# A change to a kernel

A Trainium2 kernel in raw Bass. Each change is traced through the code before it is run; then its result is given, and at the end why.

## The inputs

From the reference program:

~~~python
kernel_name = 'mk_gnn_preln_d2_gnn_r64_96c50f'
~~~

The reference program's inputs, by name, type and shape:

~~~text
x: float32 [50000, 128]
src: int32 [12500]
dst: int32 [12500]
edge_attr_128: float32 [12500, 128]
edge_weight1: float32 [12500, 1]
L0_gnn_W_in: float32 [128, 128]
L0_gnn_b_in: float32 [128]
L0_gnn_Wq: float32 [2, 128, 128]
L0_gnn_bq: float32 [2, 128]
L0_gnn_Wk: float32 [2, 128, 128]
L0_gnn_bk: float32 [2, 128]
L0_gnn_Wv: float32 [2, 128, 128]
L0_gnn_bv: float32 [2, 128]
L0_gnn_We: float32 [2, 1, 128]
L0_gnn_Wskip: float32 [2, 128, 128]
L0_gnn_bskip: float32 [2, 128]
L0_gnn_Wbeta: float32 [2, 384, 1]
L0_gnn_bn_gamma: float32 [2, 128]
L0_gnn_bn_beta: float32 [2, 128]
L1_gnn_u: float32 [64, 128]
L1_gnn_W1a: float32 [256, 256]
L1_gnn_b1a: float32 [256]
L1_gnn_W1b: float32 [256, 128]
L1_gnn_b1b: float32 [128]
L1_gnn_W2a: float32 [384, 256]
L1_gnn_b2a: float32 [256]
L1_gnn_W2b: float32 [256, 128]
L1_gnn_b2b: float32 [128]
~~~

## The kernel

This version passes the check below. Parts that the changes do not touch are left out, as marked.

~~~python
from collections import namedtuple
from contextlib import ExitStack, contextmanager
import concourse.bass as bass
from concourse import mybir
ALU = mybir.AluOpType
ACT = mybir.ActivationFunctionType
F32 = mybir.dt.float32
I32 = mybir.dt.int32
NODES, EDGES, D, HEADS, LAYERS = 50000, 12500, 128, 4, 2
HD = D // HEADS
TILE, TILES = 125, 4
CH = TILE * TILES
NCHUNK, ECHUNK = NODES // CH, EDGES // CH
# ... lines 14 to 21 left out
def made(k):
    return k + AHEAD + 1
def pipeline(eng, n, unroll, stages, peel=0):
    head = max(lag for lag, _ in stages) + peel
    turns = (n - head) // unroll
    def peeled(t):
        for lag, stage in stages:
            if 0 <= t - lag < n:
                stage(t - lag, (t - lag) % unroll, (t - lag) // unroll)
    for t in range(head):
        peeled(t)
    with eng.Fori(0, turns) as i:
        for s in range(unroll):
            for lag, stage in stages:
                d = head + s - lag
                stage(unroll * i + d, d % unroll, i + d // unroll)
    for t in range(head + unroll * turns, n + head - peel):
        peeled(t)
# ... lines 40 to 80 left out
def prepare(nc, a, w, scratch):
    with phase(nc, "prep") as ph, nc.Block() as block:
        loaded, ones_made, pool_made = ph.count("loaded"), ph.count("ones_made"), ph.count("pool_made")
# ... lines 84 to 101 left out
        psg = ph.ps("gate")
# ... lines 103 to 125 left out
                    load(t[:], a["L0_gnn_" + name].rearrange("l f -> f l"))
                load(beta3[:], a["L0_gnn_Wbeta"].rearrange("l (t f) o -> f l (t o)", t=3))
                load(ucol[:], a["L1_gnn_u"][0:1].rearrange("o f -> f o"))
                load(b2a[:], a["L1_gnn_b2a"].rearrange("(h f) -> f h", h=2))
                load(w.b1a[:], a["L1_gnn_b1a"].rearrange("(h f) -> f h", h=2))
                load(w.b1b[:], a["L1_gnn_b1b"].rearrange("(f o) -> f o", o=1))
            load(dsti[:], a["dst"].rearrange("(c p j) -> p c j", p=TILE, j=TILES))
            sp.wait_ge(pool_made, 1)
            c_last = ECHUNK - 1
            head = a["dst"][1:1 + c_last * CH]
            load(nxt[:, 0:c_last], head.rearrange("(c p j) -> p c j", p=TILE, j=TILES))
            tail = a["dst"][1 + c_last * CH:1 + c_last * CH + (TILE - 1) * TILES]
            load(nxt[0:TILE - 1, c_last], tail.rearrange("(p j) -> p j", j=TILES))
            load(nxt[TILE - 1:TILE, c_last, 0:TILES - 1], a["dst"][EDGES - TILES + 1:EDGES].rearrange("(o j) -> o j", o=1))
            sp.wait_ge(pool_made, 2)
            sp.dma_start(scratch.dst_pad[:, 0:1], minus1[:, 0:1]).then_inc(written, 16)
            sp.dma_start(scratch.dst_pad[:, EDGES + 1:EDGES + 2], minus1[:, 1:2]).then_inc(written, 16)
            sp.dma_start(scratch.dst_pad[:, 1:EDGES + 1], a["dst"].rearrange("(o e) -> o e", o=1)).then_inc(written, 16)
            sp.wait_ge(pool_made, 4)
            sp.dma_start(scratch.node_map.rearrange("(p n) w -> p (n w)", p=TILE), ident_map[:].rearrange("p n w -> p (n w)")).then_inc(written, 16)
            for c in range(ECHUNK):
                sp.dma_start(scratch.edge_row[c * CH:(c + 1) * CH].rearrange("(p j) w -> p (j w)", j=TILES),
                             edge_rows[:, c].rearrange("p j w -> p (j w)")).then_inc(written, 16)
            sp.wait_ge(dve_made, 99)
            sp.dma_start(scratch.end_index.rearrange("(c p j) -> p c j", p=TILE, j=TILES), endi[:]).then_inc(written, 16)
            sp.wait_ge(written, 16 * (5 + ECHUNK))
        all_loaded = 16 * len(n_loads)
        @block.gpsimd
        def _(pool):
            pool.memset(nxt[:], -1).then_inc(pool_made, 1)
            pool.memset(minus1[:], -1).then_inc(pool_made, 1)
            pool.iota(ident_map[:], [[1, NODES // TILE], [0, MAPW]], base=0, channel_multiplier=NODES // TILE).then_inc(pool_made, 1)
            pool.iota(edge_rows[:], [[CH, ECHUNK], [1, TILES], [0, MAPW]], base=NODES, channel_multiplier=TILES).then_inc(pool_made, 1)
            pool.memset(ones[:], 1.0).then_inc(ones_made, 1)
            pool.memset(w.ident[:], 0.0).then_inc(ones_made, 1)
# ... lines 161 to 167 stand in the diff
        def _(dve):
            n = 0
            def after(ins):
                nonlocal n
                n += 1
# ... lines 173 to 179 stand in the diff
                after(dve.tensor_tensor(gate_cols[:, l, 0:1], beta3[:, l, 0:1], beta3[:, l, 2:3], ALU.add))
                after(dve.tensor_tensor(gate_cols[:, l, 1:2], beta3[:, l, 1:2], beta3[:, l, 2:3], ALU.subtract))
                after(dve.tensor_scalar(w.gate_out[:, l], ones[:], gate_cols[:, l, 0:1], None, ALU.mult))
                after(dve.tensor_scalar(gate_x[:, l], ones[:], gate_cols[:, l, 1:2], None, ALU.mult))
            dve.wait_ge(pe_made, 1)
            after(dve.tensor_copy(wskipT[:].rearrange("p l f -> p (l f)"), ps[:, 0:LAYERS * D]))
            dve.wait_ge(pe_made, 2)
            after(dve.tensor_copy(w.gate_h[:].rearrange("p l f -> p (l f)"), psg[:, 0:LAYERS * D]))
            after(dve.tensor_copy(w.gate_b[:], psg[:, LAYERS * D:LAYERS * D + LAYERS]))
            after(dve.tensor_scalar(w.gate_bh[:], w.gate_b[:], 0.5, None, ALU.mult))
            after(dve.tensor_tensor(w.b2u[:], psg[:, 300:302], b2a[:], ALU.add))
            d, e = dsti[:].rearrange("p c j -> p (c j)"), nxt[:].rearrange("p c j -> p (c j)")
            after(dve.tensor_tensor(f1[:], d, e, ALU.not_equal))
            after(dve.scalar_tensor_tensor(out=f2[:], in0=d, scalar=float(-NOWHERE), in1=f1[:], op0=ALU.add, op1=ALU.mult))
            after(dve.tensor_scalar(endi[:].rearrange("p c j -> p (c j)"), f2[:], float(NOWHERE), None, ALU.add))
            dve.sem_inc(dve_made, 99 - n)
# ... lines 196 to 202 stand in the diff
            pe.wait_ge(dve_made, 4 * LAYERS + 1)
            for l in range(LAYERS):
                pe.matmul(psg[:, l * D:(l + 1) * D], wskipT[:, l], gate_x[:, l], start=True, stop=True)
                pe.matmul(psg[:, LAYERS * D + l:LAYERS * D + l + 1], gate_x[:, l], w.bskip[:, l:l + 1], start=True, stop=True)
            for h in range(2):
                last = pe.matmul(psg[:, 300 + h:301 + h], w2u[:, h * 128:(h + 1) * 128], ucol[:], start=True, stop=True)
            last.then_inc(pe_made, 1)
def norm_stats(dve, x, st, stats_made):
    for j in range(x.shape[1]):
        last = dve.bn_stats(st[:, j], x[:, j])
    last.then_inc(stats_made, 1)
def norm_aggr(dve, st, mv, stats_seen, aggr_made):
    dve.sem_inc(stats_seen, 1)
    for j in range(st.shape[1]):
        last = dve.bn_aggr(mv[:, j], st[:, j])
    last.then_inc(aggr_made, 1)
def norm_bias(dve, nb, mv, rstd, sem):
    dve.scalar_tensor_tensor(out=nb, in0=mv[:, :, 0], scalar=-1.0, in1=rstd, op0=ALU.mult, op1=ALU.mult).then_inc(sem, 1)
def norm_relu(act, xn, x, rstd, nb, sem):
    for j in range(x.shape[1]):
        last = act.activation(xn[:, j], x[:, j], ACT.Relu, bias=nb[:, j:j + 1], scale=rstd[:, j:j + 1])
    last.then_inc(sem, 1)
def to_T(pe, ps, rows, ident, sem):
    for j in range(TILES):
        last = pe.transpose(ps[:, j * TILE:(j + 1) * TILE], rows[:, j], ident[0:TILE, 0:TILE])
    last.then_inc(sem, 1)
def to_rows(pe, ps, t, ident, ordered, sem):
    for j in range(TILES):
        last = pe.transpose(ps[0:TILE, j * D:(j + 1) * D], tile_cols(t, j, ordered), ident[:])
    last.then_inc(sem, 1)
def dense_first(nc, a, w, scratch):
    U = 4
    with phase(nc, "first") as ph:
        x = ph.sb("x", [TILE, U, TILES, D])
        xn = ph.sb("xn", [TILE, 2, TILES, D])
# ... lines 238 to 252 left out
        names = "stats seen aggr eps rstd nb xn xT h0 w_in h1 xz sig y ystats".split()
        m = Group(**{n: ph.stage(n + "_made") for n in names})
        with nc.Block() as block:
# ... lines 256 to 272 left out
            def _(dve):
# ... lines 274 to 281 left out
                def bias(k, q, r):
# ... lines 283 to 285 left out
                def make_h1(k, q, r):
                    dve.wait_ge(m.w_in, made(k))
                    dve.wait_ge(m.xz, made(k - U))
                    dve.wait_ge(h1_stored[q], 16 * r + 16)
                    dve.tensor_scalar(h1[:, q], psW[q % 2][:, 0:CH], w.b_in[:, 0:1], 0.0, ALU.add, ALU.max).then_inc(m.h1, 1)
                def make_y(k, q, r):
                    dve.wait_ge(m.sig, made(k))
                    dve.wait_ge(m.ystats, made(k - U))
                    dve.wait_ge(y_stored[q], 16 * r + 16)
                    dve.scalar_tensor_tensor(out=y[:, q], in0=psX[q % 2][:, 0:CH], scalar=w.bskip[:, 0:1],
                                             in1=sig[:, q % 2], op0=ALU.add, op1=ALU.mult).then_inc(m.y, 1)
                def ystats(k, q, r):
                    dve.wait_ge(m.y, made(k))
                    dve.bn_stats(w.ystats[:, bass.ds(k * 6, 6)], y[:, q]).then_inc(m.ystats, 1)
                pipeline(dve, NCHUNK, U, [(1, bias), (0, stats), (4, make_h1), (0, aggr), (6, make_y), (7, ystats)])
            @block.gpsimd
            def _(pool):
                def make_rstd(k, q, r):
                    pool.wait_ge(m.aggr, made(k))
                    pool.wait_ge(m.xn, made(k - 2))
                    pool.tensor_tensor(ve[:, q % 2], mv[:, q % 2, :, 1], w.eps[0:TILE, 0:TILES], ALU.add).then_inc(m.eps, 1)
                    pool.wait_ge(m.eps, made(k))
                    pool.tensor_tensor(rstd[:, q % 2], ve[:, q % 2], w.power[0:TILE, 0:TILES], ALU.pow).then_inc(m.rstd, 1)
                pipeline(pool, NCHUNK, U, [(0, make_rstd)])
            @block.tensor
            def _(pe):
# ... lines 312 to 319 left out
                def skip(k, q, r):
# ... lines 321 to 323 left out
                    pe.matmul(psX[q % 2][:, 0:CH], w.Wskip[:, 0], h1[:, q], start=True, stop=True).then_inc(m.xz, 1)
                pipeline(pe, NCHUNK, U, [(0, turn), (1, first), (3, skip)])
            @block.scalar
            def _(act):
# ... lines 328 to 331 left out
                def make_h0(k, q, r):
                    act.wait_ge(m.xT, made(k))
                    act.wait_ge(m.w_in, made(k - 2))
                    act.activation(h0[:, q % 2], psT[q % 2][:, 0:CH], ACT.Identity).then_inc(m.h0, 1)
                def make_sig(k, q, r):
                    act.wait_ge(m.xz, made(k))
                    act.wait_ge(m.y, made(k - 2))
                    act.activation(sig[:, q % 2], psZ[q % 2][:, 0:CH], ACT.Sigmoid, bias=w.gate_b[:, 0:1]).then_inc(m.sig, 1)
                pipeline(act, NCHUNK, U, [(0, make_xn), (1, make_h0), (4, make_sig)])
def batch_norm_params(nc, w, l):
    with phase(nc, f"bn{l}") as ph, nc.Block() as block:
# ... lines 343 to 349 left out
        def _(dve):
# ... lines 351 to 356 left out
            after(dve.bn_aggr(agg[:, 0], w.ystats[:]))
            after(dve.bn_aggr(agg[:, 1], w.wends[:]))
            after(dve.bn_aggr(agg[:, 2], w.ends[:]))
            after(dve.tensor_tensor(sq[:], agg[:, :, 0], agg[:, :, 0], ALU.mult))
            after(dve.tensor_tensor(sq[:], sq[:], agg[:, :, 1], ALU.add))
            after(dve.tensor_tensor(tmp[:, 0:1], agg[:, 1, 0:1], agg[:, 2, 0:1], ALU.subtract))
            after(dve.scalar_tensor_tensor(out=tmp[:, 1:2], in0=tmp[:, 0:1], scalar=ratio, in1=agg[:, 0, 0:1], op0=ALU.mult, op1=ALU.add))
            after(dve.tensor_tensor(tmp[:, 2:3], sq[:, 2:3], sq[:, 1:2], ALU.subtract))
            after(dve.scalar_tensor_tensor(out=tmp[:, 3:4], in0=tmp[:, 2:3], scalar=ratio, in1=sq[:, 0:1], op0=ALU.mult, op1=ALU.add))
            after(dve.tensor_tensor(tmp[:, 4:5], tmp[:, 1:2], tmp[:, 1:2], ALU.mult))
# ... lines 367 to 369 left out
            after(dve.tensor_tensor(w.bn[:, 0:1], w.gamma[:, l:l + 1], rs[:, 1:2], ALU.mult))
            after(dve.tensor_tensor(tmp[:, 6:7], tmp[:, 1:2], w.bn[:, 0:1], ALU.mult))
            after(dve.tensor_tensor(w.bn[:, 1:2], w.beta[:, l:l + 1], tmp[:, 6:7], ALU.subtract))
        @block.gpsimd
        def _(pool):
            pool.wait_ge(done, 12)
            pool.tensor_tensor(rs[:, 1:2], rs[:, 0:1], w.power[:, 0:1], ALU.pow).then_inc(pool_done, 1)
def dense_second(nc, a, w, scratch):
    U = 4
    with phase(nc, "second") as ph:
# ... lines 380 to 392 left out
        m = Group(**{n: ph.stage(n + "_made") for n in "bn h2 turned rows xz sig y ystats".split()})
        with nc.Block() as block:
# ... lines 395 to 418 left out
            def _(act):
                def bn(k, q, r):
                    act.wait_ge(y_loaded[q], 16 * r + 16)
                    act.wait_ge(m.h2, made(k - 2))
                    act.activation(act1[:, q % 2], yin[:, q], ACT.Relu, bias=w.bn[:, 1:2], scale=w.bn[:, 0:1]).then_inc(m.bn, 1)
# ... lines 424 to 428 left out
                def make_sig(k, q, r):
                    act.wait_ge(m.xz, made(k))
                    act.wait_ge(m.y, made(k - 2))
                    act.activation(sig[:, q % 2], psZ[q % 2][:, 0:CH], ACT.Sigmoid, bias=w.gate_b[:, 1:2]).then_inc(m.sig, 1)
                pipeline(act, NCHUNK, U, [(0, bn), (2, make_rows), (2, make_sig)])
            @block.vector
            def _(dve):
                def make_h2(k, q, r):
# ... lines 437 to 439 left out
                    dve.wait_ge(m.xz, made(k - U))
                    dve.tensor_tensor(h2[:, q], act1[:, q % 2], hin[:, q], ALU.add).then_inc(m.h2, 1)
                def make_y(k, q, r):
                    dve.wait_ge(m.sig, made(k))
                    dve.wait_ge(m.ystats, made(k - U))
                    dve.wait_ge(y_stored[q], 16 * r + 16)
                    dve.scalar_tensor_tensor(out=y[:, q], in0=psX[q % 2][:, 0:CH], scalar=w.bskip[:, 1:2],
                                             in1=sig[:, q % 2], op0=ALU.add, op1=ALU.mult).then_inc(m.y, 1)
                def ystats(k, q, r):
                    dve.wait_ge(m.y, made(k))
                    dve.bn_stats(w.ystats[:, bass.ds(k * 6, 6)], y[:, q]).then_inc(m.ystats, 1)
                pipeline(dve, NCHUNK, U, [(0, make_h2), (3, make_y), (4, ystats)])
            @block.tensor
            def _(pe):
# ... lines 454 to 457 left out
                def skip(k, q, r):
                    pe.wait_ge(m.y, made(k - 2))
                    pe.matmul(psZ[q % 2][:, 0:CH], w.gate_h[:, 1], h2[:, q], start=True, stop=True)
                    pe.matmul(psX[q % 2][:, 0:CH], w.Wskip[:, 1], h2[:, q], start=True, stop=True).then_inc(m.xz, 1)
                pipeline(pe, NCHUNK, U, [(0, turn), (0, skip)])
def dense_last(nc, a, w, scratch, out):
    U = 8
    with phase(nc, "last") as ph:
# ... lines 466 to 487 left out
        names = "bn h3 turned x1 x1b stats seen aggr eps rstd nb xn xT g hidden hid0 hid1 o_ps o"
        m = Group(**{n: ph.stage(n + "_made") for n in names.split()})
        with nc.Block() as block:
# ... lines 491 to 520 left out
            def _(act):
                def bn(k, q, r):
# ... lines 523 to 525 left out
                    act.activation(act1[:, q % 2], yin[:, q4], ACT.Relu, bias=w.bn[:, 1:2], scale=w.bn[:, 0:1]).then_inc(m.bn, 1)
# ... lines 527 to 530 left out
                def make_g(k, q, r):
                    act.wait_ge(m.xT, made(k))
                    act.wait_ge(m.hidden, made(k - 2))
                    act.activation(g[:, q % 2], psT[:, 0:CH], ACT.Identity).then_inc(m.g, 1)
                def make_hid0(k, q, r):
                    act.wait_ge(m.hidden, made(k))
                    act.wait_ge(m.o_ps, made(k - 2))
                    act.activation(hid[:, q % 2, 0], psH[q % 2][0][:, 0:CH], ACT.Relu, bias=w.b2u[:, 0:1]).then_inc(m.hid0, 1)
                pipeline(act, NCHUNK, U, [(3, make_xn), (0, bn), (4, make_g), (6, make_hid0)])
            @block.gpsimd
            def _(pool):
                def make_rstd(k, q, r):
                    pool.wait_ge(m.aggr, made(k))
                    pool.wait_ge(m.xn, made(k - 2))
                    pool.tensor_tensor(ve[:, q % 2], mv[:, q % 2, :, 1], w.eps[0:TILE, 0:TILES], ALU.add).then_inc(m.eps, 1)
                    pool.wait_ge(m.eps, made(k))
                    pool.tensor_tensor(rstd[:, q % 2], ve[:, q % 2], w.power[0:TILE, 0:TILES], ALU.pow).then_inc(m.rstd, 1)
# ... lines 548 to 553 left out
            def _(dve):
# ... lines 555 to 576 left out
                def bias(k, q, r):
# ... lines 578 to 591 left out
                pipeline(dve, NCHUNK, U, [(3, bias), (0, make_h3), (2, make_x1), (8, make_o), (2, stats), (6, make_hid1), (2, aggr)])
# ... lines 593 to 635 left out
def edge_first(nc, a, w, scratch):
    U = 4
    N2 = 2 * TILES
    with phase(nc, "efirst") as ph:
# ... lines 640 to 651 left out
        cont = ph.sb("cont", [128, 2, CH])
# ... lines 653 to 665 left out
        names = "stats aggr_seen aggr eps rstd nb xn xT h0 w_in h1d h1s xz sig yw cont begun cnt rcnt ywn ywstats init"
        m = Group(**{n: ph.stage(n + "_made") for n in names.split()})
        per = 16 * 3 * TILES
        with nc.Block() as block:
# ... lines 670 to 703 left out
            def _(pool):
# ... lines 705 to 711 left out
                def make_rstd(k, q, r):
                    pool.wait_ge(m.aggr, made(k))
                    pool.wait_ge(m.xn, made(k - U))
                    pool.tensor_tensor(ve[:, q], mv[:, q, :, 1], w.eps[0:TILE, 0:N2], ALU.add).then_inc(m.eps, 1)
                    pool.wait_ge(m.eps, made(k))
                    pool.tensor_tensor(rstd[:, q], ve[:, q], w.power[0:TILE, 0:N2], ALU.pow).then_inc(m.rstd, 1)
                pipeline(pool, ECHUNK, U, [(0, fetch), (1, make_rstd)])
            @block.vector
            def _(dve):
                dve.memset(ones[:], 1.0)
                dve.memset(cnt[:, U - 1, CH - 1:CH], 0.0).then_inc(m.init, 1)
                dve.wait_ge(m.init, made(0))
# ... lines 724 to 731 left out
                def bias(k, q, r):
# ... lines 733 to 735 left out
                def make_h1(k, q, r):
                    dve.wait_ge(m.w_in, made(k))
                    dve.wait_ge(m.xz, made(k - U))
# ... lines 739 to 742 left out
                def make_cont(k, q, r):
                    dve.wait_ge(win_loaded[q], 16 * r + 16)
                    dve.wait_ge(m.ywn, made(k - 2))
                    dve.tensor_tensor(cont[:, q % 2], win[:, q, 2:CH + 2], win[:, q, 1:CH + 1], ALU.is_equal).then_inc(m.cont, 1)
                def count(k, q, r):
# ... lines 748 to 750 left out
                    dve.tensor_tensor_scan(cnt[:, q], begun[:], ones[:], cnt[:, (q - 1) % U, CH - 1:CH], ALU.mult, ALU.add).then_inc(m.cnt, 1)
# ... lines 752 to 754 left out
                def make_yw(k, q, r):
                    dve.wait_ge(m.sig, made(k))
                    dve.wait_ge(yw_stored[q], 16 * r + 16)
                    dve.scalar_tensor_tensor(out=yw[:, q], in0=psX[:, 0:CH], scalar=w.bskip[:, 0:1],
                                             in1=sig[:], op0=ALU.add, op1=ALU.mult).then_inc(m.yw, 1)
                    dve.wait_ge(m.yw, made(k))
                    dve.wait_ge(m.cont, made(k))
                    dve.wait_ge(m.ywstats, made(k - 1))
                    dve.scalar_tensor_tensor(out=ywn[:], in0=cont[:, q % 2], scalar=-1.0, in1=yw[:, q], op0=ALU.add, op1=ALU.mult).then_inc(m.ywn, 1)
                    dve.wait_ge(m.ywn, made(k))
                    dve.bn_stats(w.wends[:, bass.ds(k * 6, 6)], ywn[:]).then_inc(m.ywstats, 1)
                pipeline(dve, ECHUNK, U, [(1, bias), (0, stats), (0, aggr), (1, make_h1), (1, make_cont), (1, count), (1, make_yw)])
            @block.tensor
            def _(pe):
# ... lines 769 to 780 left out
                def skip(k, q, r):
# ... lines 782 to 784 left out
                    pe.matmul(psX[:, 0:CH], w.Wskip[:, 0], h1[:, q, 0], start=True, stop=True).then_inc(m.xz, 1)
                pipeline(pe, ECHUNK, U, [(0, turn), (0, first), (0, skip)])
            @block.scalar
            def _(act):
# ... lines 789 to 792 left out
                def make_h0(k, q, r):
                    act.wait_ge(m.xT, made(k))
                    act.wait_ge(m.w_in, made(k - 2))
                    act.activation(by_edge(h0[:, q % 2, 0]), by_tile(psT[0]), ACT.Identity)
                    act.activation(by_edge(h0[:, q % 2, 1]), by_tile(psT[1]), ACT.Identity).then_inc(m.h0, 1)
                def make_sig(k, q, r):
                    act.wait_ge(m.xz, made(k))
                    act.wait_ge(m.yw, made(k - 1))
                    act.activation(sig[:], psZ[:, 0:CH], ACT.Sigmoid, bias=w.gate_b[:, 0:1]).then_inc(m.sig, 1)
                pipeline(act, ECHUNK, U, [(0, make_xn), (0, make_h0), (0, make_sig)])
def map_sources(nc, a, scratch):
    U = 4
# ... lines 805 to 812 left out
        with nc.Block() as block:
            @block.sync
            def _(sp):
                ph.start(sp)
                def load(k, q, r):
                    hold(sp, ph.seen, taken, made(k - U))
                    sp.dma_start(si[:, q], index_slot(a["src"], k * CH)).then_inc(idx_loaded[q], 16)
                def store(k, q, r):
                    hold(sp, ph.seen, taken, made(k))
                    sp.dma_start(index_slot(scratch.src_row, k * CH), sr[:, q]).then_inc(stored[q], 16)
                pipeline(sp, ECHUNK, U, [(0, load), (2, store)])
                for q in range(U):
                    sp.wait_ge(stored[q], 16 + 16 * len(range(q, ECHUNK, U)))
            @block.gpsimd
            def _(pool):
                def fetch(k, q, r):
                    pool.wait_ge(idx_loaded[q], 16 * r + 16)
                    pool.wait_ge(taken, made(k - U))
                    gather(pool, ph.seen, rows[:, q], scratch.node_map, si[:, q], moved[q])
                pipeline(pool, ECHUNK, U, [(0, fetch)])
            @block.vector
            def _(dve):
                def take(k, q, r):
                    dve.wait_ge(moved[q], per * r + per)
                    dve.wait_ge(stored[q], 16 * r + 16)
                    dve.tensor_copy(sr[:, q], rows[:, q, :, 0]).then_inc(taken, 1)
                pipeline(dve, ECHUNK, U, [(0, take)])
def attention(nc, a, w, scratch, l):
    U = 4
    with phase(nc, f"att{l}") as ph:
        hd, hs = ph.sb("hd", [128, U, CH]), ph.sb("hs", [128, U, CH])
        ew = ph.sb("ew", [1, U, CH])
        win = ph.sb("win", [128, U, CH + 2], I32)
        qs, prod = ph.sb("qs", [128, 2, CH]), ph.sb("prod", [128, 2, CH])
        cont, apart = ph.sb("cont", [128, U, CH + 1]), ph.sb("apart", [128, 2, CH])
# ... lines 848 to 862 stand in the diff
            def _(sp):
                ph.start(sp)
                def load(k, q, r):
                    hold(sp, ph.seen, m.gated, made(k - U))
                    sp.dma_start(hd[:, q], cols_of(scratch.hdT, k * CH)).then_inc(in_loaded[q], 16)
                    sp.dma_start(hs[:, q], cols_of(scratch.hsT, k * CH)).then_inc(in_loaded[q], 16)
                    sp.dma_start(ew[:, q], a["edge_weight1"][bass.ds(k * CH, CH), :].rearrange("e o -> o e")).then_inc(in_loaded[q], 16)
                    hold(sp, ph.seen, m.cont, made(k - U))
                    sp.dma_start(win[:, q], edge_window(scratch, k * CH)).then_inc(in_loaded[q], 16)
                def store(k, q, r):
                    hold(sp, ph.seen, m.yn, made(k))
                    sp.dma_start(cols_of(scratch.ydT, k * CH), yn[:, q]).then_inc(yn_stored[q], 16)
                pipeline(sp, ECHUNK, U, [(0, load), (5, store)])
                for q in range(U):
                    sp.wait_ge(yn_stored[q], 16 + 16 * len(range(q, ECHUNK, U)))
            @block.tensor
            def _(pe):
                def qkv(k, q, r):
                    pe.wait_ge(in_loaded[q], 64 * r + 64)
                    pe.wait_ge(m.qs, made(k - 1))
                    pe.wait_ge(m.prod, made(k - 1))
                    pe.wait_ge(m.pv, made(k - 2))
                    pe.matmul(psQ[:, 0:CH], w.Wq[:, l], hd[:, q], start=True, stop=True)
                    pe.matmul(psK[:, 0:CH], w.Wk[:, l], hs[:, q], start=True, stop=False)
                    pe.matmul(psK[:, 0:CH], w.We[:, l], ew[:, q], start=False, stop=True)
                    pe.matmul(psV[q % 2][:, 0:CH], w.Wv[:, l], hs[:, q], start=True, stop=False)
                    pe.matmul(psV[q % 2][:, 0:CH], w.We[:, l], ew[:, q], start=False, stop=True).then_inc(m.qkv, 1)
                def score(k, q, r):
                    pe.wait_ge(m.prod, made(k))
                    pe.wait_ge(m.ex, made(k - 1))
                    pe.matmul(psA[:, 0:CH], w.heads[:], prod[:, q % 2], start=True, stop=True).then_inc(m.score, 1)
                def skip(k, q, r):
                    pe.wait_ge(m.dx, made(k - 1))
                    pe.wait_ge(m.th, made(k - 1))
                    pe.matmul(psX[:, 0:CH], w.Wskip[:, l], hd[:, q], start=True, stop=True)
                    pe.matmul(psZ[:, 0:CH], w.gate_h[:, l], hd[:, q], start=True, stop=False).then_inc(m.xz, 1)
# ... lines 899 to 919 stand in the diff
                    act.wait_ge(m.qkv, made(k))
                    act.wait_ge(m.prod, made(k - 2))
                    act.activation(qs[:, q % 2], psQ[:, 0:CH], ACT.Identity, bias=w.bq[:, l:l + 1]).then_inc(m.qs, 1)
                def exps(k, q, r):
                    act.wait_ge(m.ex, made(k))
                    act.wait_ge(m.num, made(k - 2))
                    act.activation(ee[:, q % 2].rearrange("p a e -> p (a e)"), ex[:, q % 2].rearrange("p a e -> p (a e)"), ACT.Exp).then_inc(m.ee, 1)
                def gate(k, q, r):
# ... lines 928 to 934 stand in the diff
                dve.memset(den[:, 1, CH - 1:CH], 0.0)
                dve.memset(num[:, 1, CH - 1:CH], 0.0).then_inc(m.init, 1)
                dve.wait_ge(m.init, made(0))
                def product(k, q, r):
                    s, p = q % 2, 1 - q % 2
                    dve.wait_ge(in_loaded[q], 64 * r + 64)
                    dve.tensor_tensor(cont[:, q], win[:, q, 1:CH + 2], win[:, q, 0:CH + 1], ALU.is_equal).then_inc(m.cont, 1)
                    dve.wait_ge(m.mx, made(k - 1))
                    dve.tensor_copy(mx[:, s, 0:1], mx[:, p, CH:CH + 1]).then_inc(m.mx0, 1)
                    dve.wait_ge(m.cont, made(k))
                    dve.tensor_scalar(apart[:, s], cont[:, q, 0:CH], -1.0, BIG, ALU.add, ALU.mult).then_inc(m.apart, 1)
                    dve.wait_ge(m.qs, made(k))
                    dve.wait_ge(m.score, made(k - 2))
                    dve.scalar_tensor_tensor(out=prod[:, s], in0=psK[:, 0:CH], scalar=w.bk[:, l:l + 1], in1=qs[:, s],
                                             op0=ALU.add, op1=ALU.mult).then_inc(m.prod, 1)
                def maximum(k, q, r):
                    s = q % 2
                    dve.wait_ge(m.score, made(k))
                    dve.wait_ge(m.apart, made(k))
                    dve.wait_ge(m.mx0, made(k))
                    dve.tensor_tensor_scan(mx[:, s, 1:CH + 1], apart[:, s], psA[:, 0:CH], mx[:, s, 0:1], ALU.add, ALU.max).then_inc(m.mx, 1)
                    dve.wait_ge(m.mx, made(k))
                    dve.wait_ge(m.ee, made(k - 2))
                    dve.tensor_tensor(ex[:, s, 1], psA[:, 0:CH], mx[:, s, 1:CH + 1], ALU.subtract)
                    dve.tensor_tensor(ex[:, s, 0], mx[:, s, 0:CH], mx[:, s, 1:CH + 1], ALU.subtract).then_inc(m.ex, 1)
                def sums(k, q, r):
                    s, p = q % 2, 1 - q % 2
                    dve.wait_ge(m.ee, made(k))
                    dve.scalar_tensor_tensor(out=keep[:, s], in0=ee[:, s, 0], scalar=1.0, in1=cont[:, q, 0:CH],
                                             op0=ALU.min, op1=ALU.mult).then_inc(m.keep, 1)
                    dve.scalar_tensor_tensor(out=pv[:, s], in0=psV[s][:, 0:CH], scalar=w.bv[:, l:l + 1], in1=ee[:, s, 1],
# ... lines 966 to 975 stand in the diff
                    dve.wait_ge(m.xz, made(k))
                    dve.wait_ge(m.o, made(k))
                    dve.scalar_tensor_tensor(out=dx[:, s], in0=psX[:, 0:CH], scalar=w.bskip[:, l:l + 1], in1=o[:, s],
                                             op0=ALU.add, op1=ALU.subtract).then_inc(m.dx, 1)
                    dve.wait_ge(m.th, made(k))
                    dve.wait_ge(m.dx, made(k))
                    dve.scalar_tensor_tensor(out=gx[:, s], in0=th[:, s], scalar=1.0, in1=dx[:, s], op0=ALU.add, op1=ALU.mult).then_inc(m.gx, 1)
                    dve.wait_ge(m.gx, made(k))
                    dve.scalar_tensor_tensor(out=y[:, s], in0=gx[:, s], scalar=0.5, in1=o[:, s], op0=ALU.mult, op1=ALU.add).then_inc(m.y, 1)
                    dve.wait_ge(m.y, made(k))
                    dve.wait_ge(yn_stored[q], 16 * r + 16)
                    dve.wait_ge(m.ystats, made(k - U))
# ... lines 988 to 994 stand in the diff
        yn, hd, yw = (ph.sb(n, [128, U, CH]) for n in ("yn", "hd", "yw"))
        xd = ph.sb("xd", [TILE, U, TILES, D])
        win = ph.sb("win", [128, U, CH + 2], I32)
        cont = ph.sb("cont", [128, U, CH])
        yb, act1, hn = (ph.sb(n, [128, U, CH]) for n in ("yb", "act1", "hn"))
        actw, hw, sig, yw2, ywn = (ph.sb(n, [128, U, CH]) for n in ("actw", "hw", "sig", "yw2", "ywn"))
        rows = ph.sb("rows", [TILE, U, TILES, D])
        psR = [ph.ps(f"psR{s}") for s in range(U)]
        psX = [ph.ps(f"psX{s}") for s in range(U)]
        psZ = [ph.ps(f"psZ{s}") for s in range(U)]
        in_loaded = ph.loaded("in_loaded", U)
        hn_stored, rows_stored = ph.stored("hn_stored", U), ph.stored("rows_stored", U)
        names = "cont yb bn hn turned rows bnw hw xz sig yw2 ywn ywstats init"
        m = Group(**{n: ph.stage(n + "_made") for n in names.split()})
        table = scratch.h2 if l == 0 else scratch.x1
        last_of_slot = m.ywstats if l == 0 else m.rows
        col = lambda k: (ECHUNK - 1) * CH - k * CH
        with nc.Block() as block:
            @block.sync
            def _(sp):
                ph.start(sp)
                def load(k, q, r):
                    hold(sp, ph.seen, last_of_slot, made(k - U))
                    hold(sp, ph.seen, m.hn, made(k - U))
                    sp.dma_start(yn[:, q], cols_of(scratch.ydT, col(k))).then_inc(in_loaded[q], 16)
                    sp.dma_start(hd[:, q], cols_of(scratch.hdT, col(k))).then_inc(in_loaded[q], 16)
                    sp.dma_start(win[:, q], edge_window(scratch, col(k))).then_inc(in_loaded[q], 16)
                    if l == 0:
                        sp.dma_start(yw[:, q], cols_of(scratch.ywT, col(k))).then_inc(in_loaded[q], 16)
                    else:
                        sp.dma_start(flat(xd, q), rows_of(scratch.xd, col(k))).then_inc(in_loaded[q], 16)
                def store(k, q, r):
                    hold(sp, ph.seen, m.hn, made(k))
                    sp.dma_start(cols_of(scratch.hdT, col(k)), hn[:, q]).then_inc(hn_stored[q], 16)
                    hold(sp, ph.seen, m.rows, made(k))
# ... lines 1030 to 1035 left out
            def _(dve):
                dve.memset(yb[:, U - 1, 0:1], 0.0).then_inc(m.init, 1)
                dve.wait_ge(m.init, made(0))
                def spread(k, q, r):
                    dve.wait_ge(in_loaded[q], 64 * r + 64)
                    dve.tensor_tensor(cont[:, q], win[:, q, 2:CH + 2], win[:, q, 1:CH + 1], ALU.is_equal).then_inc(m.cont, 1)
                    dve.wait_ge(m.cont, made(k))
                    dve.wait_ge(m.yb, made(k - 1))
                    dve.wait_ge(m.bn, made(k - U))
                    dve.tensor_tensor_scan(yb[:, q, ::-1], cont[:, q, ::-1], yn[:, q, ::-1], yb[:, 1 - q, 0:1],
                                           ALU.mult, ALU.subtract).then_inc(m.yb, 1)
                def make_h(k, q, r):
# ... lines 1048 to 1051 left out
                    if l == 0:
                        dve.wait_ge(m.bnw, made(k))
                        dve.wait_ge(m.xz, made(k - U))
# ... lines 1055 to 1059 left out
                def make_y(k, q, r):
                    dve.wait_ge(m.sig, made(k))
                    dve.scalar_tensor_tensor(out=yw2[:, q], in0=psX[q][:, 0:CH], scalar=w.bskip[:, 1:2],
                                             in1=sig[:, q], op0=ALU.add, op1=ALU.mult).then_inc(m.yw2, 1)
                    dve.wait_ge(m.yw2, made(k))
                    dve.scalar_tensor_tensor(out=ywn[:, q], in0=cont[:, q], scalar=-1.0, in1=yw2[:, q], op0=ALU.add, op1=ALU.mult).then_inc(m.ywn, 1)
# ... lines 1066 to 1069 left out
            def _(act):
                def bn(k, q, r):
                    act.wait_ge(m.yb, made(k))
                    act.wait_ge(m.hn, made(k - U))
                    act.activation(act1[:, q], yb[:, q], ACT.Relu, bias=w.bn[:, 1:2], scale=w.bn[:, 0:1]).then_inc(m.bn, 1)
                    if l == 0:
                        act.wait_ge(m.hw, made(k - U))
                        act.activation(actw[:, q], yw[:, q], ACT.Relu, bias=w.bn[:, 1:2], scale=w.bn[:, 0:1]).then_inc(m.bnw, 1)
                        act.wait_ge(m.xz, made(k))
                        act.wait_ge(m.yw2, made(k - U))
                        act.activation(sig[:, q], psZ[q][:, 0:CH], ACT.Sigmoid, bias=w.gate_b[:, 1:2]).then_inc(m.sig, 1)
# ... lines 1081 to 1085 left out
            def _(pe):
                def turn(k, q, r):
# ... lines 1088 to 1090 left out
                    if l == 0:
# ... lines 1092 to 1094 left out
                        pe.matmul(psX[q][:, 0:CH], w.Wskip[:, 1], hw[:, q], start=True, stop=True).then_inc(m.xz, 1)
                pipeline(pe, ECHUNK, U, [(0, turn)])
def edge_sources(nc, a, w, scratch):
    U = 4
    with phase(nc, "esrc") as ph:
# ... lines 1100 to 1107 left out
        with nc.Block() as block:
# ... lines 1109 to 1135 left out
            def _(act):
                def copy(k, q, r):
                    act.wait_ge(m.xT, made(k))
                    act.wait_ge(stored[q], 16 * r + 16)
                    act.activation(by_edge(hs[:, q]), by_tile(psT[q % 2]), ACT.Identity).then_inc(m.hs, 1)
                pipeline(act, ECHUNK, U, [(0, copy)])
def edge_last(nc, a, w, scratch, out):
    U = 4
    N2 = 2 * TILES
    with phase(nc, "elast") as ph:
# ... lines 1146 to 1157 left out
        cont = ph.sb("cont", [128, U, CH])
# ... lines 1159 to 1169 left out
        names = ("ends xb stats aggr_seen aggr eps rstd nb xn xT g eaT eT cont hid0 hid1 hidden psm msg tot mean "
                 "hidden2 hid20 hid21 o_ps o init")
        m = Group(**{n: ph.stage(n + "_made") for n in names.split()})
        per = 16 * TILES
        with nc.Block() as block:
# ... lines 1175 to 1191 left out
            def _(pool):
# ... lines 1193 to 1196 left out
                def make_rstd(k, q, r):
# ... lines 1198 to 1200 left out
                    pool.tensor_tensor(ve[:, s], mv[:, s, :, 1], w.eps[0:TILE, 0:N2], ALU.add).then_inc(m.eps, 1)
                    pool.wait_ge(m.eps, made(k))
                    pool.tensor_tensor(rstd[:, s], ve[:, s], w.power[0:TILE, 0:N2], ALU.pow).then_inc(m.rstd, 1)
# ... lines 1204 to 1219 left out
            def _(dve):
                dve.memset(tot[:, 1, CH - 1:CH], 0.0).then_inc(m.init, 1)
                dve.wait_ge(m.init, made(0))
# ... lines 1223 to 1227 left out
                def count(k, q, r):
                    dve.wait_ge(in_loaded[q], 48 * r + 48)
                    dve.tensor_tensor(cont[:, q], win[:, q, 1:CH + 1], win[:, q, 0:CH], ALU.is_equal).then_inc(m.cont, 1)
# ... lines 1231 to 1233 left out
                def bias(k, q, r):
# ... lines 1235 to 1241 left out
                def total(k, q, r):
# ... lines 1243 to 1245 left out
                    dve.tensor_tensor_scan(tot[:, s], cont[:, q], msg[:, s], tot[:, 1 - s, CH - 1:CH], ALU.mult, ALU.add).then_inc(m.tot, 1)
                    dve.wait_ge(m.tot, made(k))
                    dve.wait_ge(m.hidden2, made(k - 2))
                    dve.tensor_tensor(mean[:, s], tot[:, s], rcnt[:, q], ALU.mult).then_inc(m.mean, 1)
# ... lines 1250 to 1259 left out
                pipeline(dve, ECHUNK, U, [(1, bias), (2, half), (3, half2), (0, stats), (2, total), (0, count), (3, output)], peel=U)
# ... lines 1261 to 1308 left out
            def _(act):
# ... lines 1310 to 1313 left out
                def make_g(k, q, r):
                    act.wait_ge(m.xT, made(k))
                    act.wait_ge(m.hidden2, made(k - 2))
                    act.activation(by_edge(g[:, q % 2, 0]), by_tile(psT[0]), ACT.Identity)
                    act.activation(by_edge(g[:, q % 2, 1]), by_tile(psT[1]), ACT.Identity).then_inc(m.g, 1)
                def make_msg(k, q, r):
                    act.wait_ge(m.psm, made(k))
                    act.wait_ge(m.tot, made(k - 2))
                    act.activation(msg[:, q % 2], psM[:, 0:CH], ACT.Identity, bias=w.b1b[:, 0:1]).then_inc(m.msg, 1)
                def make_eT(k, q, r):
                    act.wait_ge(m.eaT, made(k))
                    act.wait_ge(m.hidden, made(k - 1))
                    act.activation(by_edge(eT[:]), by_tile(psT[0]), ACT.Identity).then_inc(m.eT, 1)
                def half(k, q, r):
                    act.wait_ge(m.hidden, made(k))
                    act.wait_ge(m.psm, made(k - 2))
                    act.activation(hid[:, q % 2, 0], psH[0][:, 0:CH], ACT.Relu, bias=w.b1a[:, 0:1]).then_inc(m.hid0, 1)
                def half2(k, q, r):
                    act.wait_ge(m.hidden2, made(k))
                    act.wait_ge(m.o_ps, made(k - 2))
                    act.activation(hid2[:, q % 2, 0], psG[0][:, 0:CH], ACT.Relu, bias=w.b2u[:, 0:1]).then_inc(m.hid20, 1)
                pipeline(act, ECHUNK, U, [(0, make_xn), (0, make_g), (1, make_msg), (0, make_eT), (0, half), (1, half2)])
def program(nc, a, out):
    dram = lambda n, s, d=F32: nc.dram_tensor(n, s, d, kind="Internal").ap()
    scratch = Group(
        dst_pad=dram("dst_pad", (1, EDGES + 2), I32), end_index=dram("end_index", (EDGES,), I32),
        node_map=dram("node_map", (NODES, MAPW), I32), edge_row=dram("edge_row", (EDGES, MAPW), I32),
        src_row=dram("src_row", (EDGES,), I32),
        hT=dram("hT", (128, NODES)), yT=dram("yT", (128, NODES)),
        h2=dram("h2_rows", (NODES + EDGES, D)), x1=dram("x1_rows", (NODES + EDGES, D)),
        xd=dram("xd_rows", (EDGES, D)), x1d=dram("x1d_rows", (EDGES, D)),
        hdT=dram("hdT", (128, EDGES)), hsT=dram("hsT", (128, EDGES)), ydT=dram("ydT", (128, EDGES)),
        ywT=dram("ywT", (128, EDGES)), rcntT=dram("rcntT", (128, EDGES)))
    with ExitStack() as ctx:
        sb = lambda n, s, d=F32: ctx.enter_context(nc.sbuf_tensor(n, s, d))
        L = LAYERS
        w = Group(
            W_in=sb("W_in", [128, D]), Wq=sb("Wq", [128, L, D]), Wk=sb("Wk", [128, L, D]), Wv=sb("Wv", [128, L, D]),
            Wskip=sb("Wskip", [128, L, D]), We=sb("We", [1, L, D]), gate_h=sb("gate_h", [128, L, D]),
            gate_out=sb("gate_out", [128, L, D]), heads=sb("heads", [128, D]), ident=sb("ident", [128, 128]),
            W1a=sb("W1a", [128, 2, 256]), W1b=sb("W1b", [128, 2, D]), W2a=sb("W2a", [128, 2, 256]),
            W2b=sb("W2b", [128, 2, D]), b_in=sb("b_in", [128, 1]), bq=sb("bq", [128, L]), bk=sb("bk", [128, L]),
# ... lines 1356 to 1362 stand in the diff
        edge_first(nc, a, w, scratch)
        map_sources(nc, a, scratch)
        attention(nc, a, w, scratch, 0)
        dense_first(nc, a, w, scratch)
        batch_norm_params(nc, w, 0)
        edge_update(nc, a, w, scratch, 0)
        dense_second(nc, a, w, scratch)
        edge_sources(nc, a, w, scratch)
        attention(nc, a, w, scratch, 1)
        batch_norm_params(nc, w, 1)
        edge_update(nc, a, w, scratch, 1)
        dense_last(nc, a, w, scratch, out)
        edge_last(nc, a, w, scratch, out)
_INS = ['x', 'src', 'dst', 'edge_attr_128', 'edge_weight1', 'L0_gnn_W_in', 'L0_gnn_b_in', 'L0_gnn_Wq', 'L0_gnn_bq',
        'L0_gnn_Wk', 'L0_gnn_bk', 'L0_gnn_Wv', 'L0_gnn_bv', 'L0_gnn_We', 'L0_gnn_Wskip', 'L0_gnn_bskip',
        'L0_gnn_Wbeta', 'L0_gnn_bn_gamma', 'L0_gnn_bn_beta', 'L1_gnn_u', 'L1_gnn_W1a', 'L1_gnn_b1a', 'L1_gnn_W1b',
        'L1_gnn_b1b', 'L1_gnn_W2a', 'L1_gnn_b2a', 'L1_gnn_W2b', 'L1_gnn_b2b']
def kernel(**inputs):
    import numpy as _np
    import concourse.bacc as _bacc
    from concourse import mybir as _mybir
    from concourse.bass_utils import run_bass_kernel_spmd as _run
    nc = _bacc.Bacc("TRN2", target_bir_lowering=False, num_devices=1)
    arrays, args = {}, {}
    for name in _INS:
        v = _np.ascontiguousarray(inputs[name])
        arrays[f"in_{name}"] = v
        args[name] = nc.dram_tensor(f"in_{name}", v.shape, _mybir.dt.from_np(v.dtype), kind="ExternalInput").ap()
    out = nc.dram_tensor("out", (NODES, D), F32, kind="ExternalOutput").ap()
    program(nc, args, out)
    return _run(nc, [arrays], core_ids=[0]).results[0]["out"]
~~~

## The check

Each version is built for the chip and then run in the instruction-level simulator with its race detector on. The run must end, and the outputs must be finite and agree with the reference within bounds. A version can fail by a data race, a semaphore race, a deadlock, NaN or inf, wrong values, a read of memory that it has not written, or a refusal by the build. The simulator fills memory that was never written with NaN and refuses most reads of bytes that still belong to an earlier tile.

## Change 1, to the kernel above

~~~diff
--- before.py
+++ after.py
@@ -161,7 +161,8 @@
             pool.memset(w.heads[:], 0.0).then_inc(ones_made, 1)
             pool.memset(w.power[:], -0.5).then_inc(ones_made, 1)
             pool.memset(w.eps[:], EPS).then_inc(ones_made, 1)
-            pool.wait_ge(ones_made, 5)
+            pool.memset(w.two[:], 2.0).then_inc(ones_made, 1)
+            pool.wait_ge(ones_made, 6)
             pool.affine_select(out=w.ident[:], in_=w.ident[:], compare_op=ALU.not_equal, fill=1.0, base=0,
                                pattern=[[-1, 128]], channel_multiplier=1).then_inc(ones_made, 1)
         @block.vector
@@ -173,7 +174,7 @@
                 ins.then_inc(dve_made, 1)
                 dve.wait_ge(dve_made, n)
             dve.wait_ge(loaded, all_loaded)
-            dve.wait_ge(ones_made, 6)
+            dve.wait_ge(ones_made, 7)
             for h in range(HEADS):
                 dve.memset(w.heads[h * HD:(h + 1) * HD, h * HD:(h + 1) * HD], float(HD) ** -0.5)
             for l in range(LAYERS):
@@ -196,7 +197,7 @@
         @block.tensor
         def _(pe):
             pe.wait_ge(loaded, all_loaded)
-            pe.wait_ge(ones_made, 6)
+            pe.wait_ge(ones_made, 7)
             for l in range(LAYERS):
                 last = pe.transpose(ps[:, l * D:(l + 1) * D], w.Wskip[:, l], w.ident[:])
             last.then_inc(pe_made, 1)
@@ -848,15 +849,14 @@
         mx = ph.sb("mx", [128, 2, CH + 1])
         ex, ee = ph.sb("ex", [128, 2, 2, CH]), ph.sb("ee", [128, 2, 2, CH])
         keep, pv = ph.sb("keep", [128, 2, CH]), ph.sb("pv", [128, 2, CH])
-        inverse = ph.sb("inverse", [128, CH])
-        den, num, rden = (ph.sb(n, [128, 2, CH]) for n in ("den", "num", "rden"))
+        den, num, lden, rden, dr, left, o0 = (ph.sb(n, [128, 2, CH]) for n in ("den", "num", "lden", "rden", "dr", "left", "o0"))
         o, th, dx, gx, y = (ph.sb(n, [128, 2, CH]) for n in ("o", "th", "dx", "gx", "y"))
         yn = ph.sb("yn", [128, U, CH])
         psQ, psK, psA, psX, psZ = (ph.ps(n) for n in ("psQ", "psK", "psA", "psX", "psZ"))
         psV = [ph.ps(f"psV{s}") for s in range(2)]
         in_loaded = ph.loaded("in_loaded", U)
         yn_stored = ph.stored("yn_stored", U)
-        names = "qkv qs prod score cont apart mx0 mx ex ee keep pv den num inverse rden o xz gated th dx gx y yn ystats init"
+        names = "qkv qs prod score cont apart mx0 mx ex ee keep pv den num lden seed dr left o0 o xz gated th dx gx y yn ystats init"
         m = Group(**{n: ph.stage(n + "_made") for n in names.split()})
         with nc.Block() as block:
             @block.sync
@@ -899,21 +899,24 @@
                 def gate(k, q, r):
                     pe.wait_ge(m.o, made(k))
                     pe.matmul(psZ[:, 0:CH], w.gate_out[:, l], o[:, q % 2], start=False, stop=True).then_inc(m.gated, 1)
-                pipeline(pe, ECHUNK, U, [(1, score), (2, skip), (0, qkv), (2, gate)])
+                pipeline(pe, ECHUNK, U, [(1, score), (3, skip), (0, qkv), (3, gate)])
             @block.gpsimd
             def _(pool):
+                def overshoot(k, q, r):
+                    s = q % 2
+                    pool.wait_ge(m.seed, made(k))
+                    pool.wait_ge(m.left, made(k - 2))
+                    pool.tensor_tensor(dr[:, s], den[:, s], rden[:, s], ALU.mult).then_inc(m.dr, 1)
+                    pool.wait_ge(m.gated, made(k - 2))
+                    pool.wait_ge(m.y, made(k - 2))
+                    pool.wait_ge(m.num, made(k))
+                    pool.tensor_tensor(o0[:, s], num[:, s], rden[:, s], ALU.mult).then_inc(m.o0, 1)
                 def divide(k, q, r):
                     s = q % 2
-                    pool.wait_ge(m.den, made(k))
-                    pool.wait_ge(m.num, made(k))
-                    pool.wait_ge(m.gated, made(k - 2))
-                    pool.wait_ge(m.y, made(k - 2))
-                    pool.tensor_tensor(rden[:, s], den[:, s], inverse[:], ALU.pow).then_inc(m.rden, 1)
-                    pool.wait_ge(m.rden, made(k))
-                    pool.tensor_tensor(o[:, s], num[:, s], rden[:, s], ALU.mult).then_inc(m.o, 1)
-                pool.memset(inverse[:], -1.0).then_inc(m.inverse, 1)
-                pool.wait_ge(m.inverse, made(0))
-                pipeline(pool, ECHUNK, U, [(0, divide)])
+                    pool.wait_ge(m.left, made(k))
+                    pool.wait_ge(m.o0, made(k))
+                    pool.tensor_tensor(o[:, s], o0[:, s], left[:, s], ALU.mult).then_inc(m.o, 1)
+                pipeline(pool, ECHUNK, U, [(0, overshoot), (0, divide)])
             @block.scalar
             def _(act):
                 def query(k, q, r):
@@ -928,7 +931,19 @@
                     act.wait_ge(m.gated, made(k))
                     act.wait_ge(m.gx, made(k - 2))
                     act.activation(th[:, q % 2], psZ[:, 0:CH], ACT.Tanh, bias=w.gate_bh[:, l:l + 1], scale=0.5).then_inc(m.th, 1)
-                pipeline(act, ECHUNK, U, [(3, gate), (1, exps), (0, query)])
+                def guess(k, q, r):
+                    s = q % 2
+                    act.wait_ge(m.den, made(k))
+                    act.wait_ge(m.seed, made(k - 2))
+                    act.activation(lden[:, s], den[:, s], ACT.Ln).then_inc(m.lden, 1)
+                    act.wait_ge(m.lden, made(k))
+                    act.wait_ge(m.o0, made(k - 2))
+                    act.activation(rden[:, s], lden[:, s], ACT.Exp, scale=-1.0).then_inc(m.seed, 1)
+                def correct(k, q, r):
+                    act.wait_ge(m.dr, made(k))
+                    act.wait_ge(m.o, made(k - 2))
+                    act.activation(left[:, q % 2], dr[:, q % 2], ACT.Identity, bias=w.two[:], scale=-1.0).then_inc(m.left, 1)
+                pipeline(act, ECHUNK, U, [(2, guess), (1, exps), (0, query), (2, correct), (3, gate)])
             @block.vector
             def _(dve):
                 dve.memset(mx[:, 1, CH:CH + 1], 0.0)
@@ -966,10 +981,11 @@
                                              op0=ALU.add, op1=ALU.mult).then_inc(m.pv, 1)
                     dve.wait_ge(m.keep, made(k))
                     dve.wait_ge(m.den, made(k - 1))
-                    dve.wait_ge(m.o, made(k - 2))
+                    dve.wait_ge(m.dr, made(k - 2))
                     dve.tensor_tensor_scan(den[:, s], keep[:, s], ee[:, s, 1], den[:, p, CH - 1:CH], ALU.mult, ALU.add).then_inc(m.den, 1)
                     dve.wait_ge(m.pv, made(k))
                     dve.wait_ge(m.num, made(k - 1))
+                    dve.wait_ge(m.o0, made(k - 2))
                     dve.tensor_tensor_scan(num[:, s], keep[:, s], pv[:, s], num[:, p, CH - 1:CH], ALU.mult, ALU.add).then_inc(m.num, 1)
                 def combine(k, q, r):
                     s = q % 2
@@ -988,7 +1004,7 @@
                     dve.scalar_tensor_tensor(out=yn[:, q], in0=cont[:, q, 1:CH + 1], scalar=-1.0, in1=y[:, s], op0=ALU.add, op1=ALU.mult).then_inc(m.yn, 1)
                     dve.wait_ge(m.yn, made(k))
                     dve.bn_stats(w.ends[:, bass.ds(k * 6, 6)], yn[:, q]).then_inc(m.ystats, 1)
-                pipeline(dve, ECHUNK, U, [(0, product), (2, combine), (0, maximum), (1, sums)])
+                pipeline(dve, ECHUNK, U, [(0, product), (3, combine), (0, maximum), (1, sums)])
 def edge_update(nc, a, w, scratch, l):
     U = 2
     with phase(nc, f"upd{l}") as ph:
@@ -1356,7 +1372,7 @@
             bv=sb("bv", [128, L]), bskip=sb("bskip", [128, L]), gamma=sb("gamma", [128, L]), beta=sb("beta", [128, L]),
             gate_b=sb("gate_b", [128, L]), gate_bh=sb("gate_bh", [128, L]), b1a=sb("b1a", [128, 2]),
             b1b=sb("b1b", [128, 1]), b2u=sb("b2u", [128, 2]), b2b=sb("b2b", [TILE, D]),
-            power=sb("power", [128, 2 * TILES]), eps=sb("eps", [128, 2 * TILES]),
+            power=sb("power", [128, 2 * TILES]), eps=sb("eps", [128, 2 * TILES]), two=sb("two", [128, 1]),
             ystats=sb("ystats", [128, 6 * NCHUNK]), ends=sb("ends", [128, 6 * ECHUNK]), wends=sb("wends", [128, 6 * ECHUNK]),
             bn=sb("bn", [128, 2]))
         prepare(nc, a, w, scratch)
~~~

### Trace

1. Hunks in order.
- prepare, Pool: adds `memset(w.two[:], 2.0)` and changes the wait before `affine_select` from 5 to 6.
- prepare, DVE and PE: `ones_made` waits go from 6 to 7.
- attention, allocation: `inverse` goes; `lden, dr, left, o0` come, each [128, 2, CH]; stages `inverse` and `rden` go, and `lden seed dr left o0` come.
- PE: `skip` and `gate` move to lag 3.
- Pool: `divide` is split into `overshoot` and `divide`.
- ACT: `guess` (Ln, then Exp) and `correct` are new.
- DVE `sums`: the wait on `m.o` becomes waits on `m.dr` and `m.o0`. `combine` moves to lag 3.
- program: `two=sb("two", [128, 1])`.

2. Is the `ones_made` count right? The increments before the wait are ones, ident, heads, power, eps, two: 6. `affine_select` makes 7. Both consumers wait for 7, so ident is complete, and `w.two` is written long before attention. Pool code that reads ident waits for 6, which includes ident's memset. The count agrees.

3. Space. CH = 500, so [128, 2, CH] is 4000 bytes per partition. The added buffers are 16000 and the removed one is 2000. The attention phase holds 16000 (hd, hs) + 8000 (ew) + 8032 + 8000 + 8016 + 4000 + 4008 + 16000 + 8000 + 28000 + 20000 + 8000 = 136056 bytes. The printed weights add about 20 KB. That is well under 208 KiB. PSUM stays at 5 + 2 = 7 banks. The stage names now number 29, three more than before; how `phase` frees semaphores is left out, but 29 plus about ten stays below the 256 on the core, of which some are reserved.

4. Index arithmetic. ECHUNK = 25. DVE, PE and ACT have head 3 and turns (25-3)//4 = 5, with the tail t = 23..27. In the loop, combine at s=0 has d=0, so k=4i, q=0, r=i; at s=3, d=3. In the tail at t=27, combine takes k=24, q=0, r=6. Pool has head 0, 6 turns, tail t=24. U is even, so q%2 equals k%2 throughout. Every chunk runs once. Store at lag 5 still waits on `m.yn`.

5. Two-slot buffers, k against k-2.
- den: the readers are Ln, the Pool product and DVE's carry. `den(k)` waits `m.dr, made(k - 2)`. dr(k-2) followed seed(k-2), which followed lden(k-2), so the Ln read is finished. The carry read is by den(k-1), waited for with `m.den, made(k - 1)`.
- num: `m.o0, made(k - 2)` covers the Pool read, and `m.num, made(k - 1)` covers the carry.
- lden: waits `m.seed, made(k - 2)`, its only reader.
- rden: read by dr and by o0. The Exp waits only `m.o0, made(k - 2)`. Does that leave the dr read uncovered? Each Q7 core takes its share of dr before its share of o0, and o0 completes only when all cores have finished, as the Trainium skill's GPSIMD reference describes. The dr product was thus done. In addition, correct(k-2) on ACT waited for `m.dr, made(k - 2)` in an earlier turn than guess(k). The read is covered twice.
- dr: waits `m.left, made(k - 2)`. left: waits `m.o, made(k - 2)`.

6. o0 and o. o0(k) waits `m.gated` and `m.y` for k-2. The o0(k-2) reader is divide(k-2), and y(k-2) itself came after DVE waited for `m.o`. o(k) comes after o0(k), so PE's gate and DVE's last read of o(k-2) are finished: `y` is the final reader of o, after dx. All reads of fresh data have waits: den through `m.den` to lden to `m.seed`, num through `m.num`, left and o0 in `divide`.

7. Does the third turn of lag break a four-slot buffer? hd[q] is read by skip(k) at PE turn k+3, and load(k+4) holds for `m.gated, made(k)`, issued after skip(k) into the same accumulation. cont[q] is read by combine(k) at DVE turn k+3, whose `dve.wait_ge(m.yn, made(k))` ends that read before product(k+4) writes at turn k+4. This leaves exactly one turn, which is enough. The hs and ew readers, in qkv(k), precede gate(k) on PE.

8. psX and psZ have one bank each. skip(k) waits `m.dx` and `m.th` for k-1, which are their readers. Between skip(k) with `start=True` on psZ and gate(k) with `start=False` there are only qkv matmuls in psQ, psK and psV, separate banks. The psZ bits are untouched.

9. Deadlock, turn t. Take t=10.
- DVE product(10) needs qs(10). ACT turn 10 first runs guess(8), needing den(8) from DVE turn 9, and exps(9), needing ex(9) from DVE turn 9. Then query(10) needs qkv(10).
- PE turn 10: score(9) needs prod(9); skip(7) needs dx(6), th(6) from turns 9; qkv(10) needs qs(9), pv(8), both turn 9; gate(7) needs o(7).
- o(7): overshoot(7) needs seed(7), ACT turn 9, gated(5), y(5); divide(7) needs left(7), ACT turn 9. All are earlier.
- ACT correct(8) needs dr(8). Pool reaches it after divide(7), and dr(8) needs seed(8), already issued in ACT turn 10. gate(7) then needs gated(7).
- DVE combine(7) needs xz(7), o(7), th(7): no dependence on later DVE work.
- DVE maximum(10) needs score(10), at the head of PE turn 11: prod(10) and ex(9). PE turn 10 is finishable as shown.
- DVE sums(9) needs ee(9), dr(7), o0(7). These are available.
- SP load(10) needs gated(6), from PE turn 9.
No cycle appears. At the first trips, waits for k-1..k-4 are negative and rest on `made` and AHEAD; no wait reaches farther back than k-U, as before.

10. Same-engine read after write. lden has `m.lden` waited, o0 has `m.o0` waited, and den, keep and pv have their existing waits. keep(k) overwrites keep(k-2), whose last reader num(k-2) was waited for in sums(k-1). Removing the `m.o` wait from sums uncovers nothing else.

11. Values. Can Ln receive 0? In each run, either mx equals the current score, so ee1 = exp(0) = 1, or mx equals the previous max, so keep = 1 and den keeps its earlier value plus a nonnegative term. At a boundary `apart` forces the first case. So den ≥ 1 always, and Ln is finite and nonnegative. r = exp(-ln den) has error e up to about 1e-4. Then o = num·r·(2 − den·r), which has error about e². `left` = -dr + 2 through bias `w.two[:]` and scale -1.0, so the sign is right.

12. Operands. `w.two` is a [128, 1] fp32 bias over 128 partitions, legal for ACTIVATE. Pool touches only SBUF in its mult products. Ln and Exp share a set, by the Trainium skill's ScalarE page; a set switch costs time, and loads are inserted before activations that need them. Nothing narrow is written to PSUM.

13. Weighing. No fault was found. The riskiest new access is the Exp write of `rden[:, s]` over two Pool readers, closed by `act.wait_ge(m.o0, made(k - 2))` with the earlier `m.dr` wait in `correct`. The one-turn margin on `cont` closes by the `m.yn` wait. What remains is the unseen AHEAD and phase helper and the Ln table handling. The forecast is a pass.

Verdict before the run: it passes the check (chance of passing: 90 in 100).

### Result

The version passed the check.

## Why change 1 passed

A near version failed with a data race:

~~~text
RaceCondition: Single-core race (core 0)
READ(ident) without proper synchronization with prior op WRITE(ident) which is Pool instruction #16, but this READ is only synchronized with Pool instructions through #15.
Prior Instruction I-132 :  PL TensorScalarAffineSelect out=[dt.float32@ident_set:[[128, 128], [1, 128]]] in=[R[Pool_val_1065353216_133], dt.float32@ident_set:[[128, 128], [1, 128]]] base=0 pattern=[[-1, 128]] channel_multiplier=1 compare_op=AluOpType.not_equal fill_value=nan  update:S[prep_ones_made]++1
[cut]
~~~

From that version to this one:

~~~diff
--- before.py
+++ after.py
@@ -198,5 +198,5 @@
         def _(pe):
             pe.wait_ge(loaded, all_loaded)
-            pe.wait_ge(ones_made, 6)
+            pe.wait_ge(ones_made, 7)
             for l in range(LAYERS):
                 last = pe.transpose(ps[:, l * D:(l + 1) * D], w.Wskip[:, l], w.ident[:])
~~~

The easiest place to break is the shared count `ones_made`. The change adds `pool.memset(w.two[:], 2.0).then_inc(ones_made, 1)` ahead of `affine_select`. Six memsets (`ones`, `w.ident`, `w.heads`, `w.power`, `w.eps`, `w.two`) now increment first, and Pool waits for 6 before it issues `affine_select`, whose own increment is the seventh. Only 7 shows that `w.ident` holds the identity; 6 shows only that its zeros and the other constants are written.

The PE program reads `w.ident[:]` in `pe.transpose`. The line that keeps it right is `pe.wait_ge(ones_made, 7)`. The near version differs only there, with 6. Its message says that the read of `ident` is synchronized with Pool instructions through #15, while the write, `TensorScalarAffineSelect`, is #16, with `update:S[prep_ones_made]++1`. That is the seventh increment, one past what the wait asked for. Before the change there were five memsets, so 6 did cover `affine_select`; the same number lost its meaning when a producer was inserted ahead of it.

The deciding rule comes from the code's counts and is confirmed by the message: a wait on a shared counting semaphore covers a write that increments it only if its value cannot be reached before that write's increment. What the near version would do on a chip was not run.

The trace in hindsight. The forecast was right. Step 2 decided it: six memsets, then `affine_select` as the seventh, and both consumers at 7. The near version shows that one less on PE is a race. Recounted: 136056 bytes, 7 banks, 29 stages against 26, 5 turns with tail 23..27. Step 9's first trips rest on `AHEAD`, whose value is left out, and step 3's semaphore total rests on the left-out `phase` helper. Step 11's "up to about 1e-4" is an estimate. The pass settles the doubts of step 13 for the checker, namely `AHEAD`, the phase helper and the values through Ln; it settles none of them for the chip.

To carry over. When a producer is inserted before others on a shared counting semaphore, recount every wait on it, on every engine, against the increment of the last write that the waiter needs.
